# A change to a kernel

A Trainium2 kernel in raw Bass. Each change is traced through the code before it is run; then its result is given, and at the end why.

## The inputs

From the reference program:

~~~python
kernel_name = 'mk_seq_postln_d2_jaxref_r8_4fcd9f'
~~~

The reference program's inputs, by name, type and shape:

~~~text
L0_attn_x: float32 [4, 512, 128]
L0_attn_W_qkv: float32 [384, 128]
L0_attn_W_out: float32 [128, 128]
L0_ffn_shared_w1: float32 [512, 128]
L0_ffn_shared_w2: float32 [128, 512]
L0_ffn_experts_w1: float32 [8, 512, 128]
L0_ffn_experts_w2: float32 [8, 128, 512]
L0_ffn_gate_w: float32 [8, 128]
L1_attn_norm_w: float32 [128]
L1_attn_W_in: float32 [128, 512]
L1_attn_conv_w: float32 [256, 1, 4]
L1_attn_W_x: float32 [256, 96]
L1_attn_W_dt: float32 [64, 256]
L1_attn_b_dt: float32 [256]
L1_attn_A_log: float32 [256, 16]
L1_attn_D_param: float32 [256]
L1_attn_W_out: float32 [256, 128]
L1_ffn_w_router: float32 [128, 8]
L1_ffn_w_gate: float32 [8, 128, 512]
L1_ffn_w_up: float32 [8, 128, 512]
L1_ffn_w_down: float32 [8, 512, 128]
L1_ffn_ws_gate: float32 [128, 512]
L1_ffn_ws_up: float32 [128, 512]
L1_ffn_ws_down: float32 [512, 128]
~~~

## The kernel

This version passes the check below. Parts that the changes do not touch are left out, as marked.

~~~python
import numpy as np
import concourse.bass as bass
from concourse import mybir
from contextlib import ExitStack, contextmanager
F32 = mybir.dt.float32
BF16 = mybir.dt.bfloat16
I32 = mybir.dt.int32
U32 = mybir.dt.uint32
ALU = mybir.AluOpType
ACT = mybir.ActivationFunctionType
AXX = mybir.AxisListType.X
ds = bass.ds
P = 128
D = 128
NB = 4
S = 512
QT = S // P
T = NB * S
NT = T // P
NE = 8
HID = 512
HB = HID // P
ROUTED = (2 * T + NE * (P - 1)) // P
PAIRS = 2 * NT
BACK = 4 * T
EI = 256
EH = EI // P
NS = 16
KC = 4
DTR = 64
BC = 2 * NS
LN_EPS = 1e-5
RMS_EPS = 1e-6
SCALE = float(D) ** -0.5
NEVER = -3.0e38
class Steps:
    def __init__(self, eng, sem):
        self.eng, self.sem, self.n, self.marks = eng, sem, 0, 0
    def mark(self, ins):
        ins.then_inc(self.sem, 1)
        self.n = self.n + 1
        self.marks += 1
    def link(self, ins):
        self.mark(ins)
        self.eng.wait_ge(self.sem, self.n)
    @contextmanager
    def loop(self, lo, hi, per):
        base, before = self.n, self.marks
        with self.eng.Fori(0, hi - lo) as i:
            self.n = base + i * per
            yield i + lo
            assert self.marks - before == per, (self.marks - before, per)
        self.n = base + (hi - lo) * per
class Share:
    def __init__(self, sem, base):
        self.sem, self.base = sem, base
    def at(self, n):
        return self.sem, n + self.base
def build(nc, a, out):
    ctx = ExitStack()
    with ctx:
        def sb(name, shape, dt=F32):
            return ctx.enter_context(nc.sbuf_tensor(name, shape, dt))
        def sem(name):
            return ctx.enter_context(nc.semaphore(name))
        xn_rows = nc.dram_tensor("xn_rows", (T, D), F32).ap()
        y_choice = nc.dram_tensor("y_choice", (2 * T, D), F32).ap()
        bc_rows = nc.dram_tensor("bc_rows", (NB * NS, 2 * S), F32).ap()
# ... lines 69 to 71 left out
        before = sb("before", [P, P])
# ... lines 73 to 104 left out
        rank8 = sb("rank8", [P, NE]); rank8i = sb("rank8i", [P, NE], I32)
        slot_row = sb("slot_row", [P, ROUTED]); slot_rowi = sb("slot_rowi", [P, ROUTED], I32)
        eq = sb("eq", [P, NT, NE]); sc = sb("sc", [P, NT, NE]); l2 = sb("l2", [P, NT, NE])
        oh = [sb(f"oh{k}", [P, NT, NE]) for k in range(2)]
# ... lines 109 to 121 left out
        row_i = sb("row_i", [P, 1], I32); row_no = sb("row_no", [P, 1])
        slot_ef = sb("slot_ef", [P, ROUTED])
        held = sb("held", [P, ROUTED]); vacant = sb("vacant", [P, ROUTED])
        held_i = sb("held_i", [P, ROUTED], U32); source = sb("source", [P, ROUTED], U32)
        dest = sb("dest", [P, ROUTED], U32)
        slot_e = sb("slot_e", [P, ROUTED], I32)
        xin = [sb(f"xin{k}", [P, D]) for k in range(4)]
        xT = [sb(f"xT{k}", [P, P]) for k in range(2)]
# ... lines 130 to 133 left out
        def area(at, *shape):
            n = int(np.prod(shape))
            v = work[:, at:at + n]
            if len(shape) == 2:
                v = v.rearrange("p (a b) -> p a b", a=shape[0])
            return v
        past = area(11792, ROUTED, NE)
        xb = area(0, QT, D)
        xbT = area(512, S)
# ... lines 143 to 147 left out
        lane_oh = area(2048, 2048).bitcast(BF16).rearrange("p (g r) -> p g r", g=PAIRS)
        slot_oh = area(4096, PAIRS * ROUTED // 2).bitcast(BF16).rearrange("p (g s) -> p g s", g=PAIRS)
        marks = area(4736, PAIRS * ROUTED).bitcast(BF16).rearrange("p (g c s) -> p g c s", g=PAIRS, c=2)
        sT = [area(6720 + 2048 * k, HB, S) for k in range(2)]
        base = [wide[:, 0:T], area(0, T)]
# ... lines 153 to 167 left out
        def halves_in(w, at):
            return w[:, at:at + EH * S].rearrange("p (h t) -> p h t", h=EH)
# ... lines 170 to 173 left out
        ps = ctx.enter_context(nc.psum_tensor("ps", [P, 8, 512], F32))
        def bank(k, n=512):
            return ps[:, k, 0:n]
        dbu = ps[:, 1:3, :]
        du = ps[:, 4:6, :]
        LOOSE = (0, 3)
        def tile_of(ap, t):
            return ap[:, ds(t * D, D)]
        def x_tile(t):
            return x_all[:, ds(t * D, D)]
        def x_seq(b):
            return x_all[:, ds(b * QT * D, QT * D)].rearrange("p (q w) -> p q w", w=D)
        def tiles(ap):
            return ap.rearrange("p (q d) -> p q d", d=D)
        def layers(name, per_layer):
            s = sem(name)
            return [Share(s, l * per_layer) for l in range(2)]
        def fills(k):
            return (ROUTED - k + 3) // 4
        ld_x = sem("ld_x"); ld_gate = sem("ld_gate"); ld_att = sem("ld_att"); ld_f0 = sem("ld_f0"); ld_f1 = sem("ld_f1"); ld_ss = sem("ld_ss")
        consts = sem("consts"); diag_set = sem("diag_set")
# ... lines 195 to 210 left out
        sh_ps = layers("sh_ps", NB * HB); gate_set = layers("gate_set", 0); sT_set = layers("sT_set", NB * HB)
        sy_ps = layers("sy_ps", NB); base_set = layers("base_set", NB)
        xin_loaded_ = [layers(f"xin_loaded{k}", 16 * fills(k)) for k in range(4)]
        xin_loaded = [[r[l] for r in xin_loaded_] for l in range(2)]
        x_ps = layers("x_ps", ROUTED); xT_set = layers("xT_set", ROUTED)
        h_ps = layers("h_ps", ROUTED); th_set = layers("th_set", 0)
        hs_set = layers("hs_set", ROUTED); hT_ps = layers("hT_ps", ROUTED)
        hT_set = layers("hT_set", ROUTED); y_ps = layers("y_ps", ROUTED)
        yout_set = layers("yout_set", ROUTED)
        ys_sent_ = [layers(f"ys_sent{k}", 16 * fills(k)) for k in range(4)]
        ys_sent = [[r[l] for r in ys_sent_] for l in range(2)]
# ... lines 222 to 227 left out
        taps_ps = sem("taps_ps"); taps_set = sem("taps_set"); bias_set = sem("bias_set"); pull_set = sem("pull_set"); rms_set = sem("rms_set")
# ... lines 229 to 239 left out
        LOOP_LO = 5
        LOOP_TRIPS = (ROUTED - 2 - LOOP_LO) // 4
        def slot_steps(loop, step):
            for i in range(-2, LOOP_LO):
                step(0, i)
            with loop as m:
                for k in range(4):
                    step(m, LOOP_LO + k)
            for i in range(LOOP_LO + 4 * LOOP_TRIPS, ROUTED + 1):
                step(0, i)
        before_ps, tiles_ps = (ps[:, 0, P + k * NT * NE:P + (k + 1) * NT * NE] for k in range(2))
        GROUPS = (((0, 1), (1, NB)), ((0, NB // 2), (NB // 2, NB)))
        def valid(i, n=ROUTED):
            return not isinstance(i, int) or 0 <= i < n
        def wait_pos(eng, s, value):
            if isinstance(value, int) and value <= 0:
                return
            eng.wait_ge(*s.at(value))
        @block.sync
        def _(sp):
            def load_seq(b):
                if not isinstance(b, int):
                    sp.wait_ge(xbT_ps, b)
                sp.dma_start(xb, a["x"][ds(b * S, S), :].rearrange("(q p) d -> p q d", p=P)).then_inc(xb_loaded, 16)
            def load_weights(done, *pairs):
                for dst, name in pairs:
                    sp.dma_start(dst[:], a[name]).then_inc(done, 16)
# ... lines 267 to 277 left out
            def keep_rows(l, b):
                sp.wait_ge(*normed_set[l].at(b + 1))
                sp.dma_start(xn_rows[ds(b * S, S), :].rearrange("(q p) d -> p q d", p=P),
                             x_seq(b) if l else normed[:, :, :]).then_inc(xs_stored[l].sem, 16)
            def moe(l):
                if l == 0:
                    with sp.Fori(0, NB - 1) as b:
                        keep_rows(0, b)
                keep_rows(l, NB - 1)
                for k in range(4):
                    sp.wait_ge(*ys_sent[l][k].at(16 * fills(k)))
                for b in range(NB):
                    if b >= 2:
                        sp.wait_ge(*gathered[l][b % 2].at(b // 2 * 32))
                    for dst, src in ((y_k[0], y_choice[b * S:(b + 1) * S, :]),
                                     (y_k[1], y_choice[T + b * S:T + (b + 1) * S, :])):
                        sp.dma_start(tiles(dst[:, b * S:(b + 1) * S]), src.rearrange("(q p) d -> p q d", p=P))\
                            .then_inc(gathered[l][b % 2].sem, 16)
# ... lines 296 to 319 left out
        def _(pe):
            mm_ = nc.tensor.matmul
            tr = nc.tensor.transpose
            pe.wait_ge(ld_att, 64)
            mm_(bank(5, P), wq[:, :], wk[:, :], start=True, stop=True).then_inc(w_ps, 1)
            mm_(bank(6, P), wv[:, :], woT[:, :], start=True, stop=True).then_inc(w_ps, 1)
            pe.wait_ge(consts, 4)
            pe.wait_ge(w_set, 2)
            def project(b):
                pe.wait_ge(xb_loaded, b * 16 + 16)
                for q in range(QT):
                    last = tr(ps[:, 6, q * P:(q + 1) * P], xb[:, q, :], ident[:, :])
                last.then_inc(xbT_ps, 1)
                pe.wait_ge(xbT_set, b + 1)
                mm_(bank(5), wqk[:, :], xbT, start=True, stop=True).then_inc(qm_ps, 1)
                for q in range(QT):
                    last = mm_(ps[:, 6, q * P:(q + 1) * P], xbT[:, q * P:(q + 1) * P], wvo[:, :], start=True, stop=True)
                last.then_inc(v_ps, 1)
            def router(l, b):
                pe.wait_ge(*normed_set[l].at(b + 1))
                for q in range(QT):
                    last = tr(ps[:, 5, q * P:(q + 1) * P], normed[:, q, :], ident[:, :])
                last.then_inc(nT_ps[l].sem, 1)
                pe.wait_ge(*nT_set[l].at(b + 1))
                for q in range(QT):
                    last = mm_(ps[:, 6, q * NE:(q + 1) * NE], nT_all[:, b * S + q * P:b * S + (q + 1) * P], gate[l][:, :],
                               start=True, stop=True)
                last.then_inc(logit_ps[l].sem, 1)
                pe.wait_ge(*logits_set[l].at(b + 1))
            def attend(b, first, final):
                pe.wait_ge(qmT_set, b + 1)
                for q in range(QT):
                    mm_(bank(q), qmT[:, q * P:(q + 1) * P], xbT, start=True, stop=True).then_inc(scores_ps, 1)
                pe.wait_ge(v_set, b + 1)
                if not final:
                    project(b + 1)
                def turn(q):
                    pe.wait_ge(probs_set, b * QT + (q + 1))
                    if q > 0 or not first:
                        pe.wait_ge(pT_set, b * QT + q)
                    for k in range(QT):
                        last = tr(ps[:, 7, k * P:(k + 1) * P], probs[:, q, k * P:(k + 1) * P], ident[:, :])
                    last.then_inc(pT_ps, 1)
                def context(q):
                    pe.wait_ge(pT_set, b * QT + (q + 1))
                    if q == 0 and not first:
                        pe.wait_ge(ctx_added, b)
                    for k in range(QT):
                        last = mm_(ps[:, 4, q * P:(q + 1) * P], pT[q % 2][:, k * P:(k + 1) * P],
                                   tile_of(v_all, b * QT + k), start=(k == 0), stop=(k == QT - 1))
                    last.then_inc(ctx_ps, 1)
                turn(0)
                for q in range(QT):
                    if q + 1 < QT:
                        turn(q + 1)
                    context(q)
                if not first:
                    router(0, b - 1)
            project(0)
            attend(0, True, False)
            pe.wait_ge(ld_gate, 32)
            for b in range(1, NB - 1):
                attend(b, False, False)
            attend(NB - 1, False, True)
            router(0, NB - 1)
            def moe(l):
                wa, wb, wc = ((w1, None, w2), (wg, wu, wd))[l]
                hbank = (4, 6)
                pe.wait_ge(*((ld_f0, 32), (ld_f1, 48))[l])
                def counts():
                    pe.wait_ge(*mask_set[l].at(1))
                    flat = mask[:, :, :].rearrange("p t e -> p (t e)")
                    mm_(before_ps, before[:, :], flat, start=True, stop=True)
                    mm_(tiles_ps, ones[:, :], flat, start=True, stop=True).then_inc(count_ps[l].sem, 1)
                    pe.wait_ge(*counts_taken[l].at(1))
                def table():
                    pe.wait_ge(*onehot_set[l].at(1))
                    for g in range(PAIRS):
                        last = mm_(ps[:, 1, 0:2 * ROUTED], lane_oh[:, g, :], marks[:, g, :, :].rearrange("p c s -> p (c s)"),
                                   start=(g == 0), stop=(g == PAIRS - 1))
                    last.then_inc(table_ps[l].sem, 1)
                def shared_up(b):
                    pe.wait_ge(*nT_set[l].at(b + 1))
                    for j in range(HB):
                        n = b * HB + j
                        own = slice(NE * HID + j * P, NE * HID + (j + 1) * P)
                        if l == 0:
                            if b > 0:
                                pe.wait_ge(*sT_set[0].at(n - HB + 1))
                            mm_(bank(4 + j), w1[:, own], nT_all[:, b * S:(b + 1) * S], start=True, stop=True).then_inc(sh_ps[0].sem, 1)
                        else:
                            if n >= 2:
                                pe.wait_ge(*sT_set[1].at(n - 1))
                            mm_(bank(4 + j % 2), wg[:, own], nT_all[:, b * S:(b + 1) * S], start=True, stop=True)
                            mm_(bank(6 + j % 2), wu[:, own], nT_all[:, b * S:(b + 1) * S], start=True, stop=True)\
                                .then_inc(sh_ps[1].sem, 1)
                def shared_down(b):
                    pe.wait_ge(*sT_set[l].at((b + 1) * HB))
                    if b >= 2:
                        pe.wait_ge(*base_set[l].at(b - 1))
                    for q in range(QT):
                        for j in range(HB):
                            last = mm_(ps[:, 2 + b % 2, q * P:(q + 1) * P], sT[b % 2][:, j, q * P:(q + 1) * P],
                                       wc[:, NE * HID + j * D:NE * HID + (j + 1) * D], start=(j == 0), stop=(j == HB - 1))
                    last.then_inc(sy_ps[l].sem, 1)
                shared_up(0)
                if l == 0:
                    shared_up(1)
                    counts()
                else:
                    counts()
                    shared_up(1)
                shared_down(0)
                shared_up(2)
                shared_down(1)
                shared_up(3)
                table()
                shared_down(2)
                shared_down(3)
                pe.wait_ge(*expert_set[l].at(1))
                pe.wait_ge(*base_set[l].at(NB))
                expert = {}
                def expert_of(i, k):
                    if isinstance(i, int):
                        expert.clear()
                        return pe.value_load(slot_e[0:1, i:i + 1], min_val=0, max_val=NE * HID)
                    if k not in expert:
                        expert[k] = pe.value_load(slot_e[0:1, ds(i, 1)], min_val=0, max_val=NE * HID)
                    return expert[k]
                def step(m, k):
                    i = m * 4 + k
                    x, h, t, y = i + 2, i + 1, i, i - 1
                    if valid(x):
                        q = (k + 2) % 4
                        pe.wait_ge(*xin_loaded[l][q].at((m + (k + 2) // 4 + 1) * 16))
                        wait_pos(pe, xT_set[l], x)
                        tr(bank(0, P), xin[q][:, 0:D], ident[:, :]).then_inc(x_ps[l].sem, 1)
                    if valid(h):
                        p = (k + 1) % 2
                        e = expert_of(h, k + 1)
                        pe.wait_ge(*xT_set[l].at(h + 1))
                        wait_pos(pe, hs_set[l], h - 1)
                        last = mm_(bank(hbank[0] + p), xT[p][:, :], wa[:, ds(e, HID)], start=True, stop=True)
                        if wb is not None:
                            last = mm_(bank(hbank[1] + p), xT[p][:, :], wb[:, ds(e, HID)], start=True, stop=True)
                        last.then_inc(h_ps[l].sem, 1)
                        if not isinstance(h, int) and k < LOOP_LO + 3:
                            expert_of(h + 1, k + 2)
                    if valid(t):
                        p = k % 2
                        pe.wait_ge(*hs_set[l].at(t + 1))
                        wait_pos(pe, hT_set[l], t - 1)
                        for j in range(HB):
                            last = tr(ps[:, 2 + p, j * P:(j + 1) * P], hs[p][:, j * P:(j + 1) * P], ident[:, :])
                        last.then_inc(hT_ps[l].sem, 1)
                    if valid(y):
                        p = (k - 1) % 2
                        e = expert_of(y, k - 1)
                        pe.wait_ge(*hT_set[l].at(y + 1))
                        wait_pos(pe, yout_set[l], y)
                        for j in range(HB):
                            last = mm_(bank(1, D), hT[p][:, j * P:(j + 1) * P], wc[:, ds(e + j * D, D)],
                                       start=(j == 0), stop=(j == HB - 1))
                        last.then_inc(y_ps[l].sem, 1)
                slot_steps(pe.Fori(0, LOOP_TRIPS), step)
            moe(0)
            pe.wait_ge(ld_ss, 16 * 10)
            pe.wait_ge(diag_set, 2 + EH)
            for k in range(2):
                mm_(bank(6 + k), ones[:, :], tap_diag[:, k * 512:(k + 1) * 512], start=True, stop=True)
            mm_(ps[0:DTR + 1, LOOSE[1], 0:EI], ones[:, 0:DTR + 1], bias_diag, start=True, stop=True).then_inc(taps_ps, 1)
            pe.wait_ge(a_set, 2)
            def turn_xn(x):
                pe.wait_ge(xn_set, x + 1)
                if x > 0:
                    pe.wait_ge(delta_set, x)
                for q in range(QT):
                    last = tr(ps[:, LOOSE[0], q * P:(q + 1) * P], xn[:, q, :], ident[:, :])
                last.then_inc(xn_ps, 1)
            def convolve(x, h):
                pe.wait_ge(xnT_set, x + 1)
                if x == 0 and h == 0:
                    pe.wait_ge(taps_set, 1)
                    pe.wait_ge(bias_set, 1)
                if h == 1 and x >= 2:
                    pe.wait_ge(o_added, x - 1)
                for k in range(KC):
                    last = mm_(bank(LOOSE[h]), w_conv[:, k, h * P:(h + 1) * P], xnT[:, k:k + S], start=(k == 0), stop=(k == KC - 1))
                last.then_inc(conv_ps, 1)
            def project_z(x, h):
                if x > 0:
                    pe.wait_ge(xa_set, x * EH + h + 1)
                mm_(bank(LOOSE[h] if x > 0 else 6 + h), w_in[:, EI + h * P:EI + (h + 1) * P], xnT[:, KC - 1:KC - 1 + S],
                    start=True, stop=True).then_inc(z_ps, 1)
            def project_low(x):
                if x == 0:
                    pe.wait_ge(xa_set, EH)
                else:
                    pe.wait_ge(zs_set, x * EH + EH)
                if x >= 2:
                    pe.wait_ge(*nT_set[1].at(x - 1))
                for h in range(EH):
                    last = mm_(ps[0:DTR + BC, LOOSE[0], :], w_x[:, h, :], xa[:, h, :], start=(h == 0), stop=(h == EH - 1))
                last.then_inc(low_ps, 1)
            def project_dt(x):
                pe.wait_ge(dts_set, x + 1)
                if x >= 2:
                    pe.wait_ge(*logits_set[1].at(x - 1))
                for h in (1, 0):
                    if h == 0:
                        pe.wait_ge(bc_set, x + 1)
                    last = mm_(bank(LOOSE[h]), w_dt[:, h * P:(h + 1) * P], dts[:, :], start=True, stop=True)
                last.then_inc(dl_ps, 1)
            def project_out(b):
                pe.wait_ge(yg_set, b + 1)
                pe.wait_ge(delta_set, min(b + 2, NB))
                for q in range(QT):
                    for h in range(EH):
                        last = mm_(ps[:, LOOSE[1], q * P:(q + 1) * P], yg[:, h, q * P:(q + 1) * P], w_out[:, h, :],
                                   start=(h == 0), stop=(h == EH - 1))
                last.then_inc(o_ps, 1)
            def turn_normed(b):
                pe.wait_ge(*normed_set[1].at(b + 1))
                pe.wait_ge(zs_set, min(b + 3, NB) * EH)
                for q in range(QT):
                    last = tr(ps[:, LOOSE[0], q * P:(q + 1) * P], x_tile(b * QT + q), ident[:, :])
                last.then_inc(nT_ps[1].sem, 1)
            def route_out(b):
                pe.wait_ge(*nT_set[1].at(b + 1))
                pe.wait_ge(o_added, b + 1)
                for q in range(QT):
                    last = mm_(ps[:, LOOSE[1], q * NE:(q + 1) * NE], nT_all[:, b * S + q * P:b * S + (q + 1) * P], gate[1][:, :],
                               start=True, stop=True)
                last.then_inc(logit_ps[1].sem, 1)
            def add_up(n, j):
                pe.wait_ge(hc_set, n + 1)
                for h in range(EH):
                    last = mm_(bank(6 + h), ident[:, :], hc[j % 4][:, h, :], start=False, stop=(j == NS - 1))
                last.then_inc(y_sum, 1)
            def add_skip(b):
                if b > 0:
                    pe.wait_ge(yg_set, b)
                else:
                    pe.wait_ge(zs_set, EH)
                for h in range(EH):
                    mm_(bank(6 + h), d_diag[h][:, :], xa[:, h, :], start=True, stop=False)
            def states(b):
                after, before = b > 0, b < NB - 1
                if after:
                    add_up(b * NS - 2, NS - 2)
                for j in range(NS):
                    if j == 0 and after:
                        add_up(b * NS - 1, NS - 1)
                    if before and j == 1:
                        turn_xn(b + 1)
                    if j == 2:
                        add_skip(b)
                    if after and j == 3:
                        project_out(b - 1)
                    if before and j in (4, 5):
                        convolve(b + 1, j - 4)
                    if before and j in (6, 7):
                        project_z(b + 1, j - 6)
                    if after and j == 8:
                        turn_normed(b - 1)
                    if after and j == 9:
                        route_out(b - 1)
                    if before and j == 10:
                        project_low(b + 1)
                    if before and j == 11:
                        project_dt(b + 1)
                    if j >= 2:
                        add_up(b * NS + (j - 2), j - 2)
            turn_xn(0)
            for h in range(EH):
                convolve(0, h)
            project_z(0, 0)
            project_low(0)
            project_z(0, 1)
            project_dt(0)
            for b in range(NB):
# ... lines 601 to 608 left out
        def _(act):
            A = nc.scalar.activation
            steps = Steps(act, act_step)
            def cp(dst, src, **kw):
                return A(dst, src, ACT.Copy, **kw)
# ... lines 614 to 617 left out
            def project(b):
                act.wait_ge(xbT_ps, b + 1)
                cp(xbT, bank(6)).then_inc(xbT_set, 1)
            def values(b):
                act.wait_ge(v_ps, b + 1)
                cp(v_all[:, ds(b * S, S)], bank(6)).then_inc(v_set, 1)
            def router(l, b, k=5):
                act.wait_ge(*nT_ps[l].at(b + 1))
                cp(nT_all[:, b * S:(b + 1) * S], bank(k)).then_inc(nT_set[l].sem, 1)
            def attend(b, first, final):
                def soften(q):
                    act.wait_ge(nmax_set, b * QT + (q + 1))
                    A(probs[:, q, :], bank(q), ACT.Exp, bias=nmx[:, q:q + 1], scale=SCALE,
                      accum_out=rs[:, q:q + 1]).then_inc(probs_set, 1)
# ... lines 632 to 652 left out
            def moe(l):
                def exp_gaps():
                    act.wait_ge(*gap_set[l].at(1))
                    A(egap[:, :], gap[:, :], ACT.Exp).then_inc(egap_set[l].sem, 1)
                    if l:
                        act.wait_ge(*gap_set[l].at(2))
                        A(sc[:, :, :], l2[:, :, :], ACT.Exp).then_inc(egap_set[l].sem, 1)
                def step(m, k):
                    i = m * 4 + k
                    h, t, y = i + 1, i, i - 1
                    if valid(h):
                        p = (k + 1) % 2
                        act.wait_ge(*h_ps[l].at(h + 1))
                        if l:
                            wait_pos(act, hs_set[l], h - 1)
                            A(th[p], bank(4 + p), ACT.Silu).then_inc(th_set[l].sem, 1)
                        else:
                            wait_pos(act, hT_ps[l], h - 1)
                            A(hs[p], bank(4 + p), ACT.Silu).then_inc(hs_set[l].sem, 1)
                    if valid(t):
                        p = k % 2
                        act.wait_ge(*hT_ps[l].at(t + 1))
                        wait_pos(act, y_ps[l], t - 1)
                        cp(hT[p], bank(2 + p)).then_inc(hT_set[l].sem, 1)
                    if valid(y):
                        q = (k - 1) % 4
                        act.wait_ge(*y_ps[l].at(y + 1))
                        wait_pos(act, ys_sent[l][q], (m + (k - 1) // 4) * 16)
                        cp(yout[q][:, :], bank(1, D)).then_inc(yout_set[l].sem, 1)
                def shared_silu(b):
                    for j in range(HB):
                        n = b * HB + j
                        act.wait_ge(*sh_ps[l].at(n + 1))
                        if l == 0:
                            if b >= 2:
                                act.wait_ge(*sy_ps[0].at(b - 1))
                            A(sT[b % 2][:, j, :], bank(4 + j), ACT.Silu).then_inc(sT_set[0].sem, 1)
                        else:
                            if n >= 2:
                                act.wait_ge(*sT_set[1].at(n - 1))
                            A(th[j % 2], bank(4 + j % 2), ACT.Silu).then_inc(gate_set[1].sem, 1)
                for b in range(NB):
                    shared_silu(b)
                exp_gaps()
                slot_steps(act.Fori(0, LOOP_TRIPS), step)
# ... lines 698 to 702 left out
            def scale_rows(x):
                if x == 0:
                    act.wait_ge(pull_set, 1)
                    for q in range(QT):
                        last = A(xn[:, q, :], tile_of(base[0], q), ACT.Identity, bias=pull[:, q:q + 1],
                                 scale=inv2[:, 1, q:q + 1])
                else:
                    act.wait_ge(rms_set, 1)
                    act.wait_ge(*layer_out[0].at(x + 1))
# ... lines 712 to 715 left out
            def take_xnT(x):
                act.wait_ge(xn_ps, x + 1)
                A(xnT[:, KC - 1:KC - 1 + S], bank(LOOSE[0]), ACT.Copy, scale=norm_w[:, 0:1]).then_inc(xnT_set, 1)
            def activate(x):
                for h in range(EH):
                    act.wait_ge(conv_ps, x * EH + (h + 1))
                    A(xa[:, h, :], bank(LOOSE[h]), ACT.Silu).then_inc(xa_set, 1)
            def activate_z(x, halves=range(EH)):
                for h in halves:
                    act.wait_ge(z_ps, x * EH + (h + 1))
                    if x >= 2:
                        act.wait_ge(yg_set, x - 1)
                    A(zs[x % 2][:, h, :], bank(LOOSE[h] if x > 0 else 6 + h), ACT.Silu).then_inc(zs_set, 1)
            def take_low(x):
                act.wait_ge(low_ps, x + 1)
                cp(dts[0:DTR, :], ps[0:DTR, LOOSE[0], :]).then_inc(dts_set, 1)
                if x > 0:
                    act.wait_ge(bc_stored, x * 32)
                cp(bc[DTR:DTR + BC, :], ps[DTR:DTR + BC, LOOSE[0], :]).then_inc(bc_set, 1)
            def soft_parts(x):
# ... lines 736 to 742 left out
                if x == 0:
                    A(u1, u2, ACT.Identity, bias=1.0).then_inc(soft_one, 1)
                else:
                    steps.link(A(u1, u2, ACT.Identity, bias=1.0))
                    A(u3, u1, ACT.Copy, bias=-1.0).then_inc(soft_one, 1)
            def soft_log(x):
                act.wait_ge(soft_one, x + 1)
                A(u1 if x > 0 else u3, u1, ACT.Ln).then_inc(soft_ln, 1)
            def apply_norm(b):
                act.wait_ge(*rstd_set[1].at(b + 1))
                act.wait_ge(o_added, b + 1)
                for q in range(QT):
                    last = A(x_tile(b * QT + q), pre[:, q, :], ACT.Identity, bias=shift[:, q:q + 1], scale=rstd[:, q:q + 1])
                last.then_inc(normed_set[1].sem, 1)
            def decay(n, j):
                if n >= 2:
                    act.wait_ge(st_set, n - 1)
                for h in range(EH):
                    lo = 1 if h else 0
                    last = A(dA[j % 2][:, h, lo:S], delta[:, h, lo:S], ACT.Exp, scale=a_neg[:, j + h * NS:j + h * NS + 1])
                last.then_inc(dA_set, 1)
# ... lines 764 to 804 left out
        def _(dve):
            V = nc.vector
            steps = Steps(dve, dve_step)
            link = steps.link
            def take_qm(b):
                dve.wait_ge(qm_ps, b + 1)
                V.tensor_copy(qmT, bank(5)).then_inc(qmT_set, 1)
            def take_logits(l, b, k=6):
                dve.wait_ge(*logit_ps[l].at(b + 1))
                V.tensor_copy(logits[:].rearrange("p t e -> p (t e)")[:, ds(b * QT * NE, QT * NE)],
                              ps[:, k, 0:QT * NE]).then_inc(logits_set[l].sem, 1)
            def norm_stats(done):
                for q in range(QT):
                    steps.mark(V.bn_stats(stats[:, q, :], pre[:, q, :]))
                dve.wait_ge(dve_step, steps.n)
                V.tensor_copy(stats_n[:, :], stats[:, :, 0])
                for q in range(QT - 1):
                    V.bn_aggr(mv[:, q, :], stats[:, q, :])
                done(V.bn_aggr(mv[:, QT - 1, :], stats[:, QT - 1, :]))
            NORM_STEPS = QT
            def norm_apply(l, b):
                dve.wait_ge(*rstd_set[l].at(b + 1))
                for q in range(QT):
                    last = V.tensor_scalar(normed[:, q, :], pre[:, q, :], mv[:, q, 0:1], rstd[:, q:q + 1],
                                           ALU.subtract, ALU.mult)
                last.then_inc(normed_set[l].sem, 1)
            def reuse(l, b):
                dve.wait_ge(*xs_stored[l].at(b * 16 + 16))
                dve.wait_ge(*kept[l].at(b + 1))
            def attend_norm(b):
                dve.wait_ge(ctx_ps, b * QT + QT)
                for q in range(QT):
                    last = V.scalar_tensor_tensor(out=pre[:, q, :], in0=ps[:, 4, q * P:(q + 1) * P],
                                                  scalar=rinv[:, q:q + 1], in1=x_tile(b * QT + q),
                                                  op0=ALU.mult, op1=ALU.add)
                last.then_inc(ctx_added, 1)
                dve.wait_ge(ctx_added, b + 1)
                norm_stats(lambda ins: ins.then_inc(stats_set[0].sem, 1))
                norm_apply(0, b)
            ATT_NORM = NORM_STEPS
# ... lines 845 to 873 left out
            def moe(l):
                tok_exp = [P, NT, NE]
                def over_e(ap):
                    return ap.unsqueeze(2).to_broadcast(tok_exp)
                def over_t(ap):
                    return ap.unsqueeze(1).to_broadcast(tok_exp)
                def routing():
# ... lines 881 to 902 left out
                    link(V.tensor_copy(tot[:, :, :], tiles_ps.rearrange("p (t e) -> p e t", e=NE)))
                    V.tensor_copy(pos[:, :, :].rearrange("p t e -> p (t e)"), before_ps).then_inc(counts_taken[l].sem, 1)
                    yield
                    dve.wait_ge(*counts_taken[l].at(1))
                    flat = "p e t -> p (e t)"
                    link(V.tensor_tensor_scan(incl[:, :, :].rearrange(flat), carry[:, :, :].rearrange(flat),
                                              tot[:, :, :].rearrange(flat), 0.0, ALU.mult, ALU.add))
                    link(V.tensor_scalar(cnt_i[:, :], incl[:, :, NT - 1], float(P - 1), None, ALU.add))
                    link(V.tensor_scalar(cnt_i[:, :], cnt_i[:, :], 7, None, ALU.arith_shift_right))
                    yield
                    link(V.tensor_scalar(cnt[:, :], cnt_i[:, :], float(P), None, ALU.mult))
                    link(V.tensor_tensor_scan(ends[:, :], ones[:, 0:NE], cnt[:, :], 0.0, ALU.mult, ALU.add))
                    link(V.tensor_tensor(offs[:, :], ends[:, :], cnt[:, :], ALU.subtract))
                    link(V.tensor_tensor(incl[:, :, :], incl[:, :, :], tot[:, :, :], ALU.subtract))
                    link(V.tensor_tensor(pos[:, :, :], incl[:, :, :].rearrange("p e t -> p t e"),
                                         pos[:, :, :], ALU.add))
                    yield
                    link(V.tensor_tensor(pos[:, :, :], pos[:, :, :], over_t(offs[:, :]), ALU.add))
                    for k in range(2):
                        link(V.tensor_tensor(posk[:, :, :], pos[:, :, :], oh[k][:, :, :], ALU.mult))
                        link(V.reduce_sum(posf[:, k, :], posk[:, :, :], AXX))
                    yield
                    link(V.tensor_copy(posi[:, :], posf[:, :, :].rearrange("p k t -> p (k t)")))
                    V.tensor_scalar(lane_i[:, :], posi[:, :], P - 1, None, ALU.bitwise_and)
                    link(V.tensor_scalar(slot_i[:, :], posi[:, :], 7, None, ALU.arith_shift_right))
                    V.tensor_copy(lane[:, :], lane_i[:, :])
                    link(V.tensor_copy(slot_of[:, :], slot_i[:, :]))
                    yield
                    by_lane, by_slot = [P, PAIRS, P], [P, PAIRS, ROUTED]
                    link(V.tensor_tensor(slot_oh, slot_of[:, :].unsqueeze(2).to_broadcast(by_slot),
                                         count_up[:, 0:ROUTED].unsqueeze(1).to_broadcast(by_slot), ALU.is_equal))
                    V.tensor_tensor(marks[:, :, 0, :], slot_oh, group_no[:, :].unsqueeze(2).to_broadcast(by_slot), ALU.mult)
                    V.tensor_scalar(marks[:, :, 1, :], slot_oh, row_no[:, 0:1], None, ALU.mult)
                    yield
                    V.tensor_tensor(lane_oh, lane[:, :].unsqueeze(2).to_broadcast(by_lane),
                                    count_up[:, :].unsqueeze(1).to_broadcast(by_lane), ALU.is_equal).then_inc(onehot_set[l].sem, 1)
                    yield
                    shp = [P, ROUTED, NE]
                    link(V.tensor_tensor(past[:, :, :], slot_row[:, :].unsqueeze(2).to_broadcast(shp),
                                         ends[:, :].unsqueeze(1).to_broadcast(shp), ALU.is_ge))
                    link(V.reduce_sum(slot_ef[:, :], past[:, :, :], AXX))
                    V.tensor_scalar(slot_e[:, :], slot_ef[:, :], float(NE - 1), float(HID),
                                    ALU.min, ALU.mult).then_inc(expert_set[l].sem, 1)
                    yield
                    dve.wait_ge(*table_ps[l].at(1))
                    V.tensor_copy(vacant[:, :], ps[:, 1, ROUTED:2 * ROUTED])
                    link(V.tensor_scalar(held[:, :], ps[:, 1, 0:ROUTED], float(P), None, ALU.mult))
                    link(V.tensor_tensor(held[:, :], held[:, :], vacant[:, :], ALU.add))
                    link(V.tensor_scalar(held_i[:, :], held[:, :], -1.0, 0.0, ALU.add, ALU.max))
                    link(V.tensor_scalar(source[:, :], held_i[:, :], T - 1, None, ALU.bitwise_and))
                    link(V.tensor_scalar(vacant[:, :], held[:, :], 0.0, float(BACK), ALU.is_equal, ALU.mult))
                    V.scalar_tensor_tensor(out=dest[:, :], in0=held[:, :], scalar=-1.0, in1=vacant[:, :],
                                           op0=ALU.add, op1=ALU.add).then_inc(idx_set[l].sem, 1)
                    yield
                    dve.wait_ge(*egap_set[l].at(1))
                    if l:
                        dve.wait_ge(*egap_set[l].at(2))
                        link(V.reduce_sum(zsum[:, :], sc[:, :, :], AXX))
                        link(V.tensor_scalar(zsum[:, :], zsum[:, :], 1e-8, 1.0, ALU.mult, ALU.add))
                        link(V.tensor_tensor(den[:, :], zsum[:, :], egap[:, :], ALU.add))
                    else:
                        link(V.tensor_scalar(den[:, :], egap[:, :], 1.0, None, ALU.add))
                    link(V.reciprocal(gates[0][:, :], den[:, :]))
                    link(V.tensor_tensor(gates[1][:, :], gates[0][:, :], egap[:, :], ALU.mult))
                    yield
                route = routing()
                def step(m, k):
                    i = m * 4 + k
                    x, h = i + 2, i + 1
                    if valid(x):
                        p = k % 2
                        dve.wait_ge(*x_ps[l].at(x + 1))
                        wait_pos(dve, h_ps[l], x - 1)
                        V.tensor_copy(xT[p][:, :], bank(0, P)).then_inc(xT_set[l].sem, 1)
                    if l and valid(h):
                        p = (k + 1) % 2
                        dve.wait_ge(*th_set[l].at(h + 1))
                        wait_pos(dve, hT_ps[l], h - 1)
                        V.tensor_tensor(hs[p], th[p], bank(6 + p), ALU.mult).then_inc(hs_set[l].sem, 1)
                def shared_mult(b, *blocks):
                    if l == 0:
                        return
                    for j in blocks:
                        dve.wait_ge(*gate_set[1].at(b * HB + j + 1))
                        if b >= 2:
                            dve.wait_ge(*sy_ps[1].at(b - 1))
                        V.tensor_tensor(sT[b % 2][:, j, :], th[j % 2], bank(6 + j % 2), ALU.mult).then_inc(sT_set[1].sem, 1)
                def add_base(b):
                    dve.wait_ge(*sy_ps[l].at(b + 1))
                    dve.wait_ge(*(normed_set if l else kept)[l].at(b + 1))
                    V.tensor_tensor(tiles(base[l][:, b * S:(b + 1) * S]), x_seq(b), tiles(bank(2 + b % 2)),
                                    ALU.add).then_inc(base_set[l].sem, 1)
                def go_on(n=1):
                    for _ in range(n):
                        next(route)
                go_on()
                shared_mult(0, 0, 1)
                go_on()
                shared_mult(0, 2, 3)
                go_on(4)
                shared_mult(1, 0, 1)
                go_on()
                shared_mult(1, 2, 3)
                if l:
                    add_base(0)
                go_on(2)
                shared_mult(2, 0, 1)
                go_on()
                if l == 0:
                    add_base(0)
                shared_mult(2, 2, 3)
                add_base(1)
                go_on()
                shared_mult(3, 0, 1, 2, 3)
                go_on()
                add_base(2)
                add_base(3)
                go_on()
                slot_steps(dve.Fori(0, LOOP_TRIPS), step)
                if l:
                    for b in range(NB):
                        combine(l, b)
                        if b == NB // 2 - 1:
                            variances(l, 0)
                        if b == NB // 2:
                            norm_group(l, 0)
                    variances(l, 1)
                    norm_group(l, 1)
            def combine(l, b):
                own = [tile_of(base[l], b * QT + q) for q in range(QT)]
                dve.wait_ge(*gathered[l][b % 2].at((b // 2 + 1) * 32))
                for k in range(2):
                    for q in range(QT):
                        t = b * QT + q
                        steps.mark(V.scalar_tensor_tensor(out=own[q], in0=tile_of(y_k[k], t), scalar=gates[k][:, t:t + 1],
                                                          in1=own[q], op0=ALU.mult, op1=ALU.add))
                    dve.wait_ge(dve_step, steps.n)
                for q in range(QT):
                    steps.mark(V.bn_stats(all_stats[:, b * QT + q, :], own[q]))
                dve.wait_ge(dve_step, steps.n)
                for t in range(b * QT, b * QT + QT):
                    steps.mark(V.bn_aggr(all_mv[:, t, :], all_stats[:, t, :]))
            def variances(l, g):
                first, end = GROUPS[l][g]
                dve.wait_ge(dve_step, steps.n)
                v = all_mv[:, first * QT:end * QT, 1]
                V.tensor_scalar(spread[:, 1, first * QT:end * QT], v, 1.0 + RMS_EPS, RMS_EPS * LN_EPS, ALU.mult, ALU.add)
                V.tensor_scalar(spread[:, 0, first * QT:end * QT], v, LN_EPS, None, ALU.add).then_inc(var_set[l].sem, 1)
            def norm_group(l, g):
                first, end = GROUPS[l][g]
                own = slice(first * QT, end * QT)
                dve.wait_ge(*std_set[l].at(g + 1))
                if l == 0 and g == 0:
                    V.scalar_tensor_tensor(out=pull[:, own], in0=all_mv[:, own, 0], scalar=-1.0, in1=inv2[:, 1, own],
                                           op0=ALU.mult, op1=ALU.mult).then_inc(pull_set, 1)
                if l == 0 and g == 1:
                    link(V.tensor_tensor(std_inv[:, own], spread[:, 0, own], inv2[:, 0, own], ALU.mult))
                    V.tensor_tensor(rms[:, own], std_inv[:, own], inv2[:, 1, own], ALU.mult).then_inc(rms_set, 1)
                for b in range(first, end):
                    for t in range(b * QT, b * QT + QT):
                        last = V.tensor_scalar(x_tile(t), tile_of(base[l], t), all_mv[:, t, 0:1], inv2[:, 0, t:t + 1],
                                               ALU.subtract, ALU.mult)
                    last.then_inc(layer_out[l].sem, 1)
            moe(0)
            reuse(0, NB - 1)
            dve.wait_ge(a_set, 1)
            link(V.tensor_scalar(a_neg[:, :], a_neg[:, :], -1.0, None, ALU.mult))
            link(V.memset(dA[0][:, 1, 0:1], 0.0))
            V.memset(dA[1][:, 1, 0:1], 0.0).then_inc(a_set, 1)
            dve.wait_ge(taps_ps, 1)
            V.memset(xnT[:, 0:KC - 1], 0.0)
            V.tensor_tensor(w_conv[:, :, :], ps[:, 6:8, :].rearrange("p b (k e) -> p (b k) e", e=EI),
                            w_in[:, 0:EI].unsqueeze(1).to_broadcast([P, KC, EI]), ALU.mult).then_inc(taps_set, 1)
            def hand_over(x):
                if x == 0:
                    dve.wait_ge(soft_one, 1)
                    link(V.scalar_tensor_tensor(out=u2, in0=u1, scalar=-1.0, in1=u2, op0=ALU.add, op1=ALU.subtract))
                    dve.wait_ge(soft_ln, 1)
                    link(V.tensor_tensor(u2, u3, u2, ALU.subtract))
                else:
                    dve.wait_ge(soft_fix, x)
                    dve.wait_ge(dA_set, x * NS)
                V.scalar_tensor_tensor(out=delta, in0=ps[:, LOOSE[0]:LOOSE[1] + 1:LOOSE[1] - LOOSE[0], :], scalar=0.0, in1=u2,
                                       op0=ALU.max, op1=ALU.add).then_inc(delta_set, 1)
            def weigh_input(x):
                dve.wait_ge(delta_set, x + 1)
                link(V.tensor_tensor(du, delta, xa, ALU.mult))
            def gate_sum(b):
                dve.wait_ge(y_sum, b * NS + NS)
                dve.wait_ge(zs_set, b * EH + EH)
                V.tensor_tensor(yg, ps[:, 6:8, :], zs[b % 2], ALU.mult).then_inc(yg_set, 1)
            def add_residual(b):
                dve.wait_ge(o_ps, b + 1)
                if b > 0:
                    dve.wait_ge(*normed_set[1].at(b))
                V.scalar_tensor_tensor(out=pre[:, :, :], in0=x_seq(b), scalar=2.0,
                                       in1=tiles(bank(LOOSE[1])), op0=ALU.mult, op1=ALU.add).then_inc(o_added, 1)
                dve.wait_ge(o_added, b + 1)
                norm_stats(lambda ins: ins.then_inc(stats_set[1].sem, 1))
            def state(n, j, between):
                dve.wait_ge(bc_loaded[j % 4], 16 * (n // 4 + 1))
                if n >= 1:
                    dve.wait_ge(st_set, n)
                V.tensor_tensor(dbu, du, bc_all[j % 4][:, 0:S].unsqueeze(1).to_broadcast([P, EH, S]), ALU.mult)\
                    .then_inc(dbu_set, 1)
                between()
                dve.wait_ge(dbu_set, n + 1)
                dve.wait_ge(dA_set, n + 1)
                if n >= 2:
                    dve.wait_ge(hc_set, n - 1)
                V.tensor_tensor_scan(st[j % 2].rearrange("p h t -> p (h t)"),
                                     dA[j % 2].rearrange("p h t -> p (h t)"),
                                     dbu.rearrange("p h t -> p (h t)"), 0.0,
                                     ALU.mult, ALU.add).then_inc(st_set, 1)
            def states(b):
                after, before = b > 0, b < NB - 1
                for j in range(NS):
                    def between():
                        if after and j == 1:
                            gate_sum(b - 1)
                        if after and j == 4:
                            add_residual(b - 1)
                        if after and j == 10:
                            take_logits(1, b - 1, LOOSE[1])
                    state(b * NS + j, j, between)
                if before:
                    hand_over(b + 1)
                    weigh_input(b + 1)
            combine(0, 0)
            variances(0, 0)
            norm_group(0, 0)
            for b in range(1, NB):
                combine(0, b)
            variances(0, 1)
            hand_over(0)
# ... lines 1138 to 1146 left out
        def _(pool):
            G = nc.gpsimd
# ... lines 1149 to 1166 left out
            G.iota(row_i[:, :], pattern=[[1, 1]], base=1, channel_multiplier=1).then_inc(consts, 1)
            G.iota(slot_rowi[:, :], pattern=[[P, ROUTED]], base=0, channel_multiplier=0).then_inc(consts, 1)
            def diagonals():
                pool.wait_ge(ld_ss, 16 * 10)
# ... lines 1171 to 1182 left out
            def inverse_std(l, b):
                pool.wait_ge(*stats_set[l].at(b + 1))
                link(G.tensor_tensor(mv[:, :, 1], mv[:, :, 1], eps[:, 0, 0:QT], ALU.add))
                pw = G.tensor_tensor(rstd[:, :], mv[:, :, 1], half[:, 0, 0:QT], ALU.pow)
                if l == 0:
                    pw.then_inc(rstd_set[l].sem, 1)
                else:
                    link(pw)
                    link(G.tensor_tensor(shift[:, :], mv[:, :, 0], rstd[:, :], ALU.mult))
                    G.tensor_scalar(shift[:, :], shift[:, :], -1.0, None, ALU.mult).then_inc(rstd_set[l].sem, 1)
            def inverse_group(l, g):
                first, end = GROUPS[l][g]
                own = slice(first * QT, end * QT)
                pool.wait_ge(*var_set[l].at(g + 1))
                G.tensor_tensor(inv2[:, :, own], spread[:, :, own], half[:, :, own], ALU.pow).then_inc(std_set[l].sem, 1)
            def norm_attention():
                def one(b):
                    inverse_std(0, b)
                    pool.wait_ge(*normed_set[0].at(b + 1))
                    G.tensor_copy(x_seq(b), normed[:, :, :]).then_inc(kept[0].sem, 1)
                one(0)
                with steps.loop(1, NB, 1) as b:
                    one(b)
            def lost_part(x):
                pool.wait_ge(soft_one, x + 1)
                link(G.tensor_tensor(u2, u2, u3, ALU.subtract))
                pool.wait_ge(soft_ln, x + 1)
                G.tensor_tensor(u2, u2, u1, ALU.add).then_inc(soft_fix, 1)
# ... lines 1211 to 1223 left out
            def state_space():
                for g in range(2):
                    inverse_group(0, g)
                for b in range(NB):
                    states(b)
                inverse_std(1, NB - 1)
            def moe(l):
                if l == 0:
                    diagonals()
                pool.wait_ge(*idx_set[l].at(1))
                pool.wait_ge(*xs_stored[l].at(16 * NB))
                for i in range(ROUTED + 7):
                    if i < ROUTED:
                        if i >= 4:
                            pool.wait_ge(*x_ps[l].at(i - 3))
                        G.indirect_dma_start(out=xin[i % 4][:, :], out_offset=None, in_=xn_rows,
                                             in_offset=bass.IndirectOffsetOnAxis(ap=source[:, i:i + 1], axis=0))\
                            .then_inc(xin_loaded[l][i % 4].sem, 16)
                    if i >= 7:
                        y = i - 7
                        pool.wait_ge(*yout_set[l].at(y + 1))
                        G.indirect_dma_start(out=y_choice, out_offset=bass.IndirectOffsetOnAxis(ap=dest[:, y:y + 1], axis=0),
                                             in_=yout[y % 4][:, :], in_offset=None, bounds_check=2 * T - 1,
                                             oob_is_err=False).then_inc(ys_sent[l][y % 4].sem, 16)
# ... lines 1248 to 1253 left out
def kernel(**inputs):
# ... lines 1255 to 1285 left out
    args = {k: nc.dram_tensor(f"in_{k}", v.shape, mybir.dt.from_np(v.dtype), kind="ExternalInput").ap()
            for k, v in put.items()}
    out = nc.dram_tensor("out", (T, D), F32, kind="ExternalOutput").ap()
# ... lines 1289 to 1292 left out
~~~

## The check

Each version is built for the chip and then run in the instruction-level simulator with its race detector on. The run must end, and the outputs must be finite and agree with the reference within bounds. A version can fail by a data race, a semaphore race, a deadlock, NaN or inf, wrong values, a read of memory that it has not written, or a refusal by the build. The simulator fills memory that was never written with NaN and refuses most reads of bytes that still belong to an earlier tile. The race detector takes semaphore waits and drains, with what follows from them, as order. Queue order serves between TensorE's matmuls and transposes, except in the row-tile case below; on another engine it does not order a compute instruction's write after an earlier compute instruction's read, whatever the distance. It also counts as data races, when nothing orders them, two engines on one PSUM bank and 32-partition quadrant, reads included; two matmuls from different row tiles of one tiling mode into one bank and quadrant; and two Pool instructions in which different Q7 cores both read or both write the same 16 partitions, the cores being counted from each operand's start partition. A wait on an engine's compute instruction covers its earlier compute instructions. Most reads of SBUF or PSUM bytes last written under another tensor's name are refused, padding included.

## Change 1, to the kernel above

~~~diff
--- before.py
+++ after.py
@@ -434,10 +434,11 @@
                 shared_down(1)
                 shared_up(3)
                 table()
-                shared_down(2)
-                shared_down(3)
+                if l:
+                    shared_down(2)
+                    shared_down(3)
                 pe.wait_ge(*expert_set[l].at(1))
-                pe.wait_ge(*base_set[l].at(NB))
+                pe.wait_ge(*base_set[l].at(NB if l else 2))
                 expert = {}
                 def expert_of(i, k):
                     if isinstance(i, int):
@@ -482,6 +483,11 @@
                                        start=(j == 0), stop=(j == HB - 1))
                         last.then_inc(y_ps[l].sem, 1)
                 slot_steps(pe.Fori(0, LOOP_TRIPS), step)
+                if l == 0:
+                    pe.wait_ge(*hT_set[0].at(ROUTED))
+                    shared_down(2)
+                    shared_down(3)
+                    pe.wait_ge(*base_set[0].at(NB))
             moe(0)
             pe.wait_ge(ld_ss, 16 * 10)
             pe.wait_ge(diag_set, 2 + EH)
@@ -1015,10 +1021,14 @@
                 go_on()
                 shared_mult(3, 0, 1, 2, 3)
                 go_on()
-                add_base(2)
-                add_base(3)
+                if l:
+                    add_base(2)
+                    add_base(3)
                 go_on()
                 slot_steps(dve.Fori(0, LOOP_TRIPS), step)
+                if l == 0:
+                    add_base(2)
+                    add_base(3)
                 if l:
                     for b in range(NB):
                         combine(l, b)
~~~

### Trace

**1. Hunks in order.**
- PE `moe`, before the experts: for l = 0, `shared_down(2)` and `shared_down(3)` leave this place (banks 2 and 3, `sT[0]`, `sT[1]`, `sy_ps`). The wait on `base_set[0]` drops from 4 to 2.
- PE, after `slot_steps`: for l = 0, a wait on `hT_set[0]` at ROUTED, then both shared downs, then `base_set[0]` at 4.
- DVE: `add_base(2)` and `add_base(3)` for l = 0 move from before the last `go_on()` to after `slot_steps` (banks 2 and 3, `x_all`, `wide`, `base_set`).
- Layer 1 keeps its order throughout.

**2. Numbers.** T = 2048 and ROUTED = (4096 + 1016)//128 = 39. LOOP_TRIPS = (39 − 2 − 5)//4 = 8, so the steps run i = −2..4, then 5..36 in the loop, then 37..39. `base_set` and `sy_ps` have 4 per layer and `sT_set` has 16. The total increments of each are unchanged, so the layer-1 offsets of `Share` stay right.

**3. Do the expert transposes meet unread shared sums in banks 2 and 3?** At t = 0 PE writes bank 2, and at t = 1 bank 3, with `wait_pos(pe, hT_set[l], t - 1)` giving no wait yet. Their last readers are now `add_base(0)` (bank 2) and `add_base(1)` (bank 3). The kept wait `base_set[l].at(NB if l else 2)` covers exactly those two, so the lowered value matches what is still outstanding.

**4. Which waits left with the block?** `shared_down(2)` waited `sT_set` 12 and `base_set` 1; `shared_down(3)` waited `sT_set` 16 and `base_set` 2. The `base_set` value 2 is kept. `sT_set` 16 is not: before the experts PE now has only `sT_set[0].at(n - HB + 1)`, which for b = 3, n = 12..15, gives 9..12.

ACT's `A(sT[b % 2][:, j, :], bank(4 + j), ACT.Silu)` for b = 3 reads banks 4 to 7. The first expert matmul at h = 0 goes to `bank(4)`, and h = 1 to bank 5. Can it overwrite or collide with an unfinished Silu?

**5. Following step 4.** The h = 0 matmul waits `xT_set[l].at(1)`, which comes from the DVE step after `slot_steps` begins. Before that, DVE runs `dve.wait_ge(*egap_set[l].at(1))` in the last section of `routing`, provided the last `go_on` reaches it.

The `go_on` calls total 1+1+4+1+2+1+1+1+1 = 13. Ten yields are printed from the counts onward, so three fall in the part left out: fewer would exhaust the generator, more would leave the gates uncomputed in the passing version. The egap section is therefore the thirteenth and lies before `slot_steps`.

On ACT, `exp_gaps()` follows `for b in range(NB): shared_silu(b)`. A wait on `egap_set` covers all sixteen Silus. The chain Silu → egap → DVE → `xT_set` 1 → PE closes the lost wait, for the collision as well as for the overwrite.

**6. The late `shared_down(2)`.** It needs `sT_set` 12 and `base_set` 1, both long met. It writes bank 2, whose last expert reader is ACT's `cp(hT[p], bank(2 + p))` at t = 38 (p = 0); t = 37 reads bank 3. `pe.wait_ge(*hT_set[0].at(ROUTED))` means 39, so both copies are done. `shared_down(3)` writes bank 3 and needs `sT_set` 16 and `base_set` 2; also met.

While it runs, DVE's `add_base(2)` reads bank 2, a different bank, and the last ACT `yout` copy reads bank 1. The Trainium skill's PSUM page makes collisions a matter of bank and quadrant, so these do not meet. Each `start=True` here opens a 128-column group that finishes before the next q starts in that bank, so no partial sum is cut.

**7. Does anything wait in a circle?** DVE reaches `add_base(2)` after its last xT at x = 38. It waits `sy_ps` 3, which PE posts after `hT_set` 39. ACT reaches t = 38 from `h_ps` 39 and `hT_ps` 39, and `y_ps` 37 is issued by PE in the same steps. ACT's `yout` waits only on the Pool scatters, and Pool waits on `yout_set` and `x_ps`.

None of these needs `base_set` 3 or `sy_ps` 3. ACT's `shared_silu` needs `sy_ps` 1 for b = 2 and 2 for b = 3, both from the downs that stayed. PE's final `base_set` 4 needs only DVE's two adds. The circle does not exist on the printed lines.

**8. PSUM after the layer.** PE next writes taps to banks 6 and 7, and the bias product to `LOOSE[1]`, bank 3. `add_base(3)` reads bank 3; the new `pe.wait_ge(*base_set[0].at(NB))` stands between. Bank 2 is later used as `dbu` by DVE, after its own adds and many linked waits.

**9. Does `combine` read `base[0]` too early?** The new neighbours on DVE are `add_base(3)`, then `reuse`, then `link(V.tensor_scalar(a_neg...))`. The Trainium skill's VectorE page says a same-engine read after write needs a semaphore. The `link` waits on a later DVE instruction, which covers both adds. `combine(0, 2)`, the first reader of the moved halves of `wide`, comes later still. `x_seq(b)` is overwritten in layer 0 only by `norm_group` on the same queue, after those links.

**10. Do `sT[0]`, `sT[1]` and the shared columns of w2 survive the experts?** `sT` covers words 6720..10815 of `work`. The printed views stay clear: `lane_oh` 2048..4095, `slot_oh` 4096..4719, `marks` 4736..5983, `past` 11792..12103, `base[1]` 0..2047.

The definitions of `hs`, `hT`, `y_k` and the later state-space views are left out. So are the sync loads for the next parts. If any shared these bytes, the longer life would matter, most of all for `y_k`, which sync fills after `ys_sent` alone, with no link to the late downs. No printed line shows such sharing, so no fault is asserted.

The printed state-space writers (DVE `memset` of `dA`, ACT `scale_rows` behind `pull_set`, Pool behind `var_set`) all follow DVE's `add_base(3)`, hence `sy_ps` 4.

**11. Operands.** No new instruction form appears. Addresses are static, the semaphores exist, and no space grows.

**12. Weighing.** The riskiest new access is the h = 0 matmul into bank 4 without `sT_set` 16; the egap wait ahead of DVE's first `xT_set` closes it. The late write to bank 2 is closed by `hT_set` at 39, and bank 3's reuse by `base_set` at 4. What remains is an overlay in lines not printed, which would appear as a data race or as wrong values. The forecast is that the version passes.

Verdict before the run: it passes the check (chance of passing: 68 in 100).

### Result

The version passed the check.

## Why change 1 passed

A near version failed with a data race:

~~~text
PsumBankConflict: PSUM bank conflict (core 0): DVE READ(ps) and the earlier PE WRITE(ps) both use PSUM bank 3, partitions 0-31, and nothing orders them: the earlier instruction is PE instruction #721 and engine DVE is only synchronized with PE instructions through #718.
Prior Instruction I-1463 :  PE Matmult out=[dt.float32@ps_set+1536:[[4096, 65], [1, 256]]] in=[dt.float32@work_set+1024:[[12288, 128], [1, 256]], dt.float32@ones_set:[[128, 128], [1, 65]]] start_tensor_calc=True stop_tensor_calc=True tile_size=(128, 128) tile_position=(0, 0)  update:S[taps_ps]++1
[cut]
~~~

From that version to this one:

~~~diff
--- before.py
+++ after.py
@@ -488,4 +488,5 @@
                     shared_down(2)
                     shared_down(3)
+                    pe.wait_ge(*base_set[0].at(NB))
             moe(0)
             pe.wait_ge(ld_ss, 16 * 10)
~~~

The easiest place to break is bank 3 just after layer 0. `add_base(3)` now runs after DVE's `slot_steps` and reads `bank(2 + b % 2)`, which is bank 3. PE soon writes that bank with `mm_(ps[0:DTR + 1, LOOSE[1], 0:EI], ...)`, since `LOOSE = (0, 3)`. The waits in front of it on `ld_ss` and `diag_set` did not order it after that read in the near version. The added `pe.wait_ge(*base_set[0].at(NB))` orders the write after all four adds.

The near version lacks only that line. Its message shows PE #721 (I-1463) writing `ps_set+1536`, word 3 × 512, in 65 partitions × 256 columns: the bias product. DVE was synchronized through #718. That fits `sy_ps` at 4 from `shared_down(3)`, with two tap matmuls between. The reader is therefore likely `add_base(3)`; the message does not name it.

The rule is the message's: two engines on one bank and quadrant need an order. The PSUM page says a TensorE write and a VectorE read there at the same time raise an error on trn2; this kernel was not run on a chip. Before the change, the wait for `base_set` at NB ahead of the experts gave this protection.

Elsewhere, `hT_set[0].at(ROUTED)` guards the late writes to banks 2 and 3, and `egap_set` before DVE's first `xT_set` replaces the lost `sT_set` 16.

The trace in hindsight. Step 8 decided it: it names bank 3, `add_base(3)`, the bias product and the wait between. Step 5's recount holds: 13 `go_on` sections, ten printed yields.

Step 4, "PE now has only `sT_set[0].at(n - HB + 1)`": `shared_down(0)` and `shared_down(1)` still wait for 4 and 8; the highest remaining is 12.

Step 7, "ACT's `yout` waits only on the Pool scatters": it also waits for `y_ps` at y + 1, which PE posts inside the expert steps, before the late downs, so no circle follows.

Step 9, "only by `norm_group`": Pool's `norm_attention` also writes `x_seq(b)`, earlier, and `add_base` waits for it through `kept`.

Step 10, "after `ys_sent` alone": for b = 2 and 3 sync also waits for `gathered` at 32.

Step 5 infers three unseen yields. Step 10's overlay doubt over `hs`, `hT` and `y_k` rested on left-out lines; the pass settles it for the simulator.

To carry over. When PSUM reads are moved past a long phase, find the next PE write to each of those banks after the new place, and check that a wait that covers those reads stands before it.
